# Attention phase: rescheduling the gathered-row ("eat") units, their flips and the ScalarE copies that drain them

A Trainium2 kernel in raw Bass, reviewed for correctness before it was run.

## The reference

~~~python
import numpy as np
import jax
import jax.numpy as jnp
def _softmax(x, axis=-1):
    return jax.nn.softmax(x, axis=axis)
def _gelu(x):
    return jax.nn.gelu(x, approximate=True)
def _silu(x):
    return jax.nn.silu(x)
def _sigmoid(x):
    return jax.nn.sigmoid(x)
def _layernorm(x, axis=-1, eps=1e-05):
    m = jnp.mean(x, axis=axis, keepdims=True)
    v = jnp.var(x, axis=axis, keepdims=True)
    return (x - m) / jnp.sqrt(v + eps)
def _scatter_add(tgt, idx, src, axis=0):
    return tgt.at[idx].add(src)
def _segment_sum(src, seg, n):
    return jax.ops.segment_sum(src, seg, n)
kernel_name = 'mk_audio_tower_d1_tok_audfeat256_r4_81ca60'
def setup_inputs(seed: int=0):
    np.random.seed(seed)
    _w = jnp.asarray
    def _rec_inputs():
        import jax
        import jax.numpy as jnp
        _rk = jax.random.key(seed)
        x = 7.22013e-05 + 1.00017 * jax.random.normal(jax.random.fold_in(_rk, 1), (16, 750, 64), jnp.float32)
        return x
    x = _rec_inputs()
    def _L0_tok_setup():
        import jax, jax.numpy as jnp
        import numpy as np
        B, T, D = (8, 1024, 64)
        N_RECUR = 2
        TW = 15
        STRIDE = 2
        key = jax.random.key(seed)
        ks = jax.random.split(key, 8)
        glorot = (2.0 / (D + D)) ** 0.5
        X = jax.random.normal(ks[0], (B, T, D), dtype=jnp.float32)
        W_in = jax.random.normal(ks[1], (N_RECUR, D, D), dtype=jnp.float32) * glorot
        b_in = jax.random.normal(ks[2], (N_RECUR, D), dtype=jnp.float32) * 0.05
        W_out = jax.random.normal(ks[3], (N_RECUR, D, D), dtype=jnp.float32) * glorot
        b_out = jax.random.normal(ks[4], (N_RECUR, D), dtype=jnp.float32) * 0.05
        core_diag = jnp.ones((D,), dtype=jnp.float32)
        conv_filter = jax.random.normal(ks[5], (TW,), dtype=jnp.float32) * (2.0 / (TW + 1)) ** 0.5
        return {'X': X, 'W_in': W_in, 'b_in': b_in, 'W_out': W_out, 'b_out': b_out, 'core_diag': core_diag, 'conv_filter': conv_filter, 'stride': STRIDE}
    _L0_tok_all = _L0_tok_setup()
    _L0_tok_in = {k: v for k, v in _L0_tok_all.items() if k in ('W_in', 'b_in', 'W_out', 'b_out', 'core_diag', 'conv_filter')}
    del _L0_tok_all
    def _L0_attn_setup():
        import jax, jax.numpy as jnp
        import numpy as np
        B, S, D = (32, 512, 64)
        LN_EPS = 1e-05
        def layer_norm(x, g, b):
            mu = jnp.mean(x, axis=-1, keepdims=True)
            var = jnp.mean(jnp.square(x - mu), axis=-1, keepdims=True)
            return (x - mu) * jax.lax.rsqrt(var + LN_EPS) * g + b
        def gru_scan(x, w_ih, w_hh, b_ih, b_hh):
            H = w_hh.shape[1]
            xp = jnp.einsum('bsd,hd->bsh', x, w_ih) + b_ih
            xp = jnp.swapaxes(xp, 0, 1)
            h0 = jnp.zeros((x.shape[0], H), x.dtype)
            def step(h, xt):
                gh = h @ w_hh.T + b_hh
                r = jax.nn.sigmoid(xt[:, :H] + gh[:, :H])
                z = jax.nn.sigmoid(xt[:, H:2 * H] + gh[:, H:2 * H])
                n = jnp.tanh(xt[:, 2 * H:] + r * gh[:, 2 * H:])
                h_new = (1.0 - z) * n + z * h
                return (h_new, h_new)
            _, ys = jax.lax.scan(step, h0, xp)
            return jnp.swapaxes(ys, 0, 1)
        key = jax.random.key(seed)
        ks = jax.random.split(key, 16)
        s = 1.0 / np.sqrt(D)
        u = lambda k, shape: jax.random.uniform(k, shape, jnp.float32, -s, s)
        return {'x': jax.random.normal(ks[0], (B, S, D), jnp.float32), 'ln_g': jnp.ones((D,), jnp.float32), 'ln_b': jnp.zeros((D,), jnp.float32), 'fwd_w_ih': u(ks[1], (3 * D, D)), 'fwd_w_hh': u(ks[2], (3 * D, D)), 'fwd_b_ih': u(ks[3], (3 * D,)), 'fwd_b_hh': u(ks[4], (3 * D,)), 'rev_w_ih': u(ks[5], (3 * D, D)), 'rev_w_hh': u(ks[6], (3 * D, D)), 'rev_b_ih': u(ks[7], (3 * D,)), 'rev_b_hh': u(ks[8], (3 * D,)), 'gate_w': u(ks[9], (D, 2 * D)), 'gate_b': u(ks[10], (D,)), 'out_w': u(ks[11], (D, D)), 'out_b': u(ks[12], (D,))}
    _L0_attn_all = _L0_attn_setup()
    _L0_attn_in = {k: v for k, v in _L0_attn_all.items() if k in ('ln_g', 'ln_b', 'fwd_w_ih', 'fwd_w_hh', 'fwd_b_ih', 'fwd_b_hh', 'rev_w_ih', 'rev_w_hh', 'rev_b_ih', 'rev_b_hh', 'gate_w', 'gate_b', 'out_w', 'out_b')}
    del _L0_attn_all
    def _L0_ffn_setup():
        import jax, jax.numpy as jnp
        import numpy as np
        DIM = 64
        HEADS = 8
        NUM_KEYS = 64
        NUM_KV = NUM_KEYS ** 2
        PK_TOPK = 16
        FINAL_TOPK = 16
        DIM_KEY = DIM // 2
        P = 2
        def _pk(x, Wq_pk, pk_keys):
            b, n, _ = x.shape
            q = (x @ Wq_pk).reshape(b, n, P, HEADS, DIM_KEY).transpose(2, 0, 1, 3, 4)
            sim = jnp.einsum('pbnhd,pkhd->pbnhk', q, pk_keys)
            scores, idx = jax.lax.top_k(sim, PK_TOPK)
            idx0 = idx[0]
            idx1 = idx[1] * NUM_KEYS
            index = (idx0[..., :, None] + idx1[..., None, :]).reshape(b, n, HEADS, PK_TOPK * PK_TOPK)
            score = (scores[0][..., :, None] + scores[1][..., None, :]).reshape(b, n, HEADS, PK_TOPK * PK_TOPK)
            final_scores, pk_idx = jax.lax.top_k(score, FINAL_TOPK)
            final_indices = jnp.take_along_axis(index, pk_idx, axis=-1)
            final_scores = jax.nn.softmax(final_scores, axis=-1)
            return (final_scores, final_indices)
        key = jax.random.key(seed)
        ks = jax.random.split(key, 7)
        b, n = (2, 256)
        std = 0.02
        x = jax.random.normal(ks[0], (b, n, DIM), dtype=jnp.float32)
        Wq_pk = jax.random.normal(ks[1], (DIM, P * HEADS * DIM_KEY), dtype=jnp.float32) * std
        pk_keys = jax.random.normal(ks[2], (P, NUM_KEYS, HEADS, DIM_KEY), dtype=jnp.float32) * std
        Wq = jax.random.normal(ks[3], (DIM, HEADS * DIM), dtype=jnp.float32) * std
        keys_table = jax.random.normal(ks[4], (NUM_KV * HEADS, DIM), dtype=jnp.float32) * std
        values_table = jax.random.normal(ks[5], (NUM_KV * HEADS, DIM), dtype=jnp.float32) * std
        Wo = jax.random.normal(ks[6], (DIM * HEADS, DIM), dtype=jnp.float32) * std
        return {'x': x, 'Wq_pk': Wq_pk, 'pk_keys': pk_keys, 'Wq': Wq, 'keys_table': keys_table, 'values_table': values_table, 'Wo': Wo}
    _L0_ffn_all = _L0_ffn_setup()
    _L0_ffn_in = {k: v for k, v in _L0_ffn_all.items() if k in ('Wq_pk', 'pk_keys', 'Wq', 'keys_table', 'values_table', 'Wo')}
    del _L0_ffn_all
    return {'x': x, 'L0_tok_W_in': _L0_tok_in['W_in'], 'L0_tok_b_in': _L0_tok_in['b_in'], 'L0_tok_W_out': _L0_tok_in['W_out'], 'L0_tok_b_out': _L0_tok_in['b_out'], 'L0_tok_core_diag': _L0_tok_in['core_diag'], 'L0_tok_conv_filter': _L0_tok_in['conv_filter'], 'L0_attn_ln_g': _L0_attn_in['ln_g'], 'L0_attn_ln_b': _L0_attn_in['ln_b'], 'L0_attn_fwd_w_ih': _L0_attn_in['fwd_w_ih'], 'L0_attn_fwd_w_hh': _L0_attn_in['fwd_w_hh'], 'L0_attn_fwd_b_ih': _L0_attn_in['fwd_b_ih'], 'L0_attn_fwd_b_hh': _L0_attn_in['fwd_b_hh'], 'L0_attn_rev_w_ih': _L0_attn_in['rev_w_ih'], 'L0_attn_rev_w_hh': _L0_attn_in['rev_w_hh'], 'L0_attn_rev_b_ih': _L0_attn_in['rev_b_ih'], 'L0_attn_rev_b_hh': _L0_attn_in['rev_b_hh'], 'L0_attn_gate_w': _L0_attn_in['gate_w'], 'L0_attn_gate_b': _L0_attn_in['gate_b'], 'L0_attn_out_w': _L0_attn_in['out_w'], 'L0_attn_out_b': _L0_attn_in['out_b'], 'L0_ffn_Wq_pk': _L0_ffn_in['Wq_pk'], 'L0_ffn_pk_keys': _L0_ffn_in['pk_keys'], 'L0_ffn_Wq': _L0_ffn_in['Wq'], 'L0_ffn_keys_table': _L0_ffn_in['keys_table'], 'L0_ffn_values_table': _L0_ffn_in['values_table'], 'L0_ffn_Wo': _L0_ffn_in['Wo']}
def reference(x, L0_tok_W_in, L0_tok_b_in, L0_tok_W_out, L0_tok_b_out, L0_tok_core_diag, L0_tok_conv_filter, L0_attn_ln_g, L0_attn_ln_b, L0_attn_fwd_w_ih, L0_attn_fwd_w_hh, L0_attn_fwd_b_ih, L0_attn_fwd_b_hh, L0_attn_rev_w_ih, L0_attn_rev_w_hh, L0_attn_rev_b_ih, L0_attn_rev_b_hh, L0_attn_gate_w, L0_attn_gate_b, L0_attn_out_w, L0_attn_out_b, L0_ffn_Wq_pk, L0_ffn_pk_keys, L0_ffn_Wq, L0_ffn_keys_table, L0_ffn_values_table, L0_ffn_Wo):
    import jax
    import jax.numpy as jnp
    def _L0_tok_ref(X, W_in, b_in, W_out, b_out, core_diag, conv_filter, stride):
        import jax, jax.numpy as jnp
        import numpy as np
        B, T, D = (8, 1024, 64)
        N_RECUR = 2
        TW = 15
        STRIDE = 2
        out = X
        for i in range(W_in.shape[0]):
            out = jnp.tanh(out @ W_in[i] + b_in[i])
        out = jnp.abs(core_diag)[None, None, :] * out * out
        n = W_out.shape[0]
        for i in range(n):
            out = jnp.tanh(out @ W_out[n - 1 - i] + b_out[n - 1 - i])
        tw = conv_filter.shape[0]
        pad = tw // 2
        out = jnp.pad(out, ((0, 0), (pad, pad), (0, 0)))
        d = out.shape[-1]
        kernel = jnp.broadcast_to(conv_filter[:, None, None], (tw, 1, d))
        out_pool = jax.lax.conv_general_dilated(out, kernel, window_strides=(stride,), padding='VALID', dimension_numbers=('NWC', 'WIO', 'NWC'), feature_group_count=d)
        return out_pool
    def _L0_attn_ref(x, ln_g, ln_b, fwd_w_ih, fwd_w_hh, fwd_b_ih, fwd_b_hh, rev_w_ih, rev_w_hh, rev_b_ih, rev_b_hh, gate_w, gate_b, out_w, out_b):
        import jax, jax.numpy as jnp
        import numpy as np
        B, S, D = (32, 512, 64)
        LN_EPS = 1e-05
        def layer_norm(x, g, b):
            mu = jnp.mean(x, axis=-1, keepdims=True)
            var = jnp.mean(jnp.square(x - mu), axis=-1, keepdims=True)
            return (x - mu) * jax.lax.rsqrt(var + LN_EPS) * g + b
        def gru_scan(x, w_ih, w_hh, b_ih, b_hh):
            H = w_hh.shape[1]
            xp = jnp.einsum('bsd,hd->bsh', x, w_ih) + b_ih
            xp = jnp.swapaxes(xp, 0, 1)
            h0 = jnp.zeros((x.shape[0], H), x.dtype)
            def step(h, xt):
                gh = h @ w_hh.T + b_hh
                r = jax.nn.sigmoid(xt[:, :H] + gh[:, :H])
                z = jax.nn.sigmoid(xt[:, H:2 * H] + gh[:, H:2 * H])
                n = jnp.tanh(xt[:, 2 * H:] + r * gh[:, 2 * H:])
                h_new = (1.0 - z) * n + z * h
                return (h_new, h_new)
            _, ys = jax.lax.scan(step, h0, xp)
            return jnp.swapaxes(ys, 0, 1)
        residual = x
        xn = layer_norm(x, ln_g, ln_b)
        fwd_out = gru_scan(xn, fwd_w_ih, fwd_w_hh, fwd_b_ih, fwd_b_hh)
        rev_out = gru_scan(xn[:, ::-1], rev_w_ih, rev_w_hh, rev_b_ih, rev_b_hh)[:, ::-1]
        g = jax.nn.sigmoid(jnp.concatenate([fwd_out, rev_out], axis=-1) @ gate_w.T + gate_b)
        combined = g * fwd_out + (1.0 - g) * rev_out
        out = combined @ out_w.T + out_b
        return out + residual
    def _L0_ffn_ref(x, Wq_pk, pk_keys, Wq, keys_table, values_table, Wo):
        import jax, jax.numpy as jnp
        import numpy as np
        DIM = 64
        HEADS = 8
        NUM_KEYS = 64
        NUM_KV = NUM_KEYS ** 2
        PK_TOPK = 16
        FINAL_TOPK = 16
        DIM_KEY = DIM // 2
        P = 2
        def _pk(x, Wq_pk, pk_keys):
            b, n, _ = x.shape
            q = (x @ Wq_pk).reshape(b, n, P, HEADS, DIM_KEY).transpose(2, 0, 1, 3, 4)
            sim = jnp.einsum('pbnhd,pkhd->pbnhk', q, pk_keys)
            scores, idx = jax.lax.top_k(sim, PK_TOPK)
            idx0 = idx[0]
            idx1 = idx[1] * NUM_KEYS
            index = (idx0[..., :, None] + idx1[..., None, :]).reshape(b, n, HEADS, PK_TOPK * PK_TOPK)
            score = (scores[0][..., :, None] + scores[1][..., None, :]).reshape(b, n, HEADS, PK_TOPK * PK_TOPK)
            final_scores, pk_idx = jax.lax.top_k(score, FINAL_TOPK)
            final_indices = jnp.take_along_axis(index, pk_idx, axis=-1)
            final_scores = jax.nn.softmax(final_scores, axis=-1)
            return (final_scores, final_indices)
        b, n, d = x.shape
        q = (x @ Wq).reshape(b, n, HEADS, DIM) * DIM ** (-0.5)
        kv_scores, indices = _pk(x, Wq_pk, pk_keys)
        offsets = jnp.arange(HEADS, dtype=indices.dtype) * NUM_KV
        ind = indices + offsets[None, None, :, None]
        k = jnp.einsum('bnhk,bnhkd->bnhd', kv_scores, keys_table[ind])
        v = jnp.einsum('bnhk,bnhkd->bnhd', kv_scores, values_table[ind])
        sim = jnp.einsum('bihd,bjhd->bhij', q, k)
        neg = -jnp.finfo(sim.dtype).max
        causal = jnp.tril(jnp.ones((n, n), dtype=bool))
        sim = jnp.where(causal, sim, neg)
        attn = jax.nn.softmax(sim, axis=-1)
        out = jnp.einsum('bhij,bjhd->bhid', attn, v)
        out = out.transpose(0, 2, 1, 3).reshape(b, n, HEADS * DIM)
        return out @ Wo
    h = _L0_tok_ref(x, L0_tok_W_in, L0_tok_b_in, L0_tok_W_out, L0_tok_b_out, L0_tok_core_diag, L0_tok_conv_filter, 2)
    h = h + _L0_attn_ref(_layernorm(h, axis=-1), L0_attn_ln_g, L0_attn_ln_b, L0_attn_fwd_w_ih, L0_attn_fwd_w_hh, L0_attn_fwd_b_ih, L0_attn_fwd_b_hh, L0_attn_rev_w_ih, L0_attn_rev_w_hh, L0_attn_rev_b_ih, L0_attn_rev_b_hh, L0_attn_gate_w, L0_attn_gate_b, L0_attn_out_w, L0_attn_out_b)
    h = h + _L0_ffn_ref(_layernorm(h, axis=-1), L0_ffn_Wq_pk, L0_ffn_pk_keys, L0_ffn_Wq, L0_ffn_keys_table, L0_ffn_values_table, L0_ffn_Wo)
    return h
_drawn_inputs = setup_inputs
def setup_inputs(seed=0):
    import zlib
    import numpy as np
    out = dict(_drawn_inputs(seed))
    spreads = {'L0_tok_core_diag': (1.0, 0.2), 'L0_attn_ln_g': (1.0, 0.6), 'L0_attn_ln_b': (0.0, 0.558)}
    factors = {'L0_attn_fwd_w_hh': 2.907,
     'L0_attn_fwd_b_ih': 5.897,
     'L0_attn_fwd_b_hh': 8.0,
     'L0_attn_rev_w_hh': 3.361,
     'L0_attn_rev_b_ih': 4.79,
     'L0_attn_rev_b_hh': 8.0,
     'L0_attn_gate_b': 8.0,
     'L0_ffn_Wq_pk': 8.0,
     'L0_ffn_pk_keys': 8.0,
     'L0_ffn_Wq': 64.0,
     'L0_ffn_keys_table': 64.0,
     'L0_ffn_values_table': 8.0,
     'L0_ffn_Wo': 8.0}
    for name, (base, spread) in spreads.items():
        noise = np.random.default_rng([zlib.crc32(name.encode()), seed]).standard_normal(out[name].shape)
        drawn = base * np.exp(spread * noise) if base else spread * noise
        out[name] = jnp.asarray(drawn.astype(out[name].dtype))
    for name, factor in factors.items():
        out[name] = (out[name] * factor).astype(out[name].dtype)
    return out
~~~

## The kernel before

This version passed the check below.

Parts that the change does not touch are left out, as marked.

~~~python
from contextlib import ExitStack
import numpy as np
import concourse.bass as bass
from concourse import mybir
ALU = mybir.AluOpType
ACT = mybir.ActivationFunctionType
AX_X = mybir.AxisListType.X
F32 = mybir.dt.float32
U32 = mybir.dt.uint32
U16 = mybir.dt.uint16
B, T_IN, D = 16, 750, 64
TAPS, STRIDE = 15, 2
T = (T_IN - 1) // STRIDE + 1
PAD = TAPS // 2
PAIRS = B // 2
H, K, NK = 8, 16, 64
TT = 125
NT = T // TT
BLK = T_IN // TT
EPS = 1e-5
LOWEST = -3.0e38
HIGHEST = 3.0e38
HK = H * K
SEGMENTS = []
# ... lines 25 to 30 left out
CAND = sum(na * nb for _, na, nb in SEGMENTS)
GROUP = 16
RING = 3
GH = 4
DH = H - GH
CH = 2
ALLD = DH + CH
LASTC = NT - 1
GATHER_HEADS = [GH] * LASTC + [GH - CH]
TOKENS = [HK // (n * K) for n in GATHER_HEADS]
APART = [(TT - 1) // n for n in TOKENS]
PAIR_ROWS = APART[0] + 1
UNITS = [(c, range(t, min(t + GROUP, APART[c] + 1))) for c in range(NT) for t in range(0, APART[c] + 1, GROUP)]
NU = len(UNITS)
PLACES = [u % RING for u in range(NU - 1)] + [1]
REUSED = [next(d for d in range(1, NU) if PLACES[(u - d) % NU] == PLACES[u]) for u in range(NU)]
EATEN = [sum(c <= last for c, _ in UNITS) for last in range(NT)]
GATHERS = sum(len(ts) for _, ts in UNITS)
ROWS_BEFORE = [sum(len(ts) for k, ts in UNITS if k < c) for c in range(NT)]
CHUNKS = NK * NK // 128
HALF = CHUNKS // 2
CORNER = DH * HALF
STEPS = CORNER + HALF // 2
PIECE = 8
SLOTS = 4
PIECES = 4 * DH + HALF // 2
PIECE_USED = [4 * (i + 1) if i < 4 * DH else CORNER + (i - 4 * DH + 1) for i in range(PIECES)]
PARTS = 2 * DH + 2
FIRST_PACED = 54
HEADS = NT * H
LEN = 15
CODE = 2 * K
ROWCODE = GH * NK * NK
FIELDS = [
# ... lines 65 to 67 left out
EARLY = [
# ... lines 69 to 72 left out
HALVES = [("pick", CHUNKS * 128), ("moves", 16 * 128), ("drop", 2 * 128), ("ident", 128), ("place", 2 * ALLD * K)]
WIDTH = sum(w for _, w in FIELDS)
EARLY_WIDTH = sum(w for _, w in EARLY)
HALVES_WIDTH = sum(w for _, w in HALVES)
V_BTOK, V_CORE, V_LNG, V_LNB, V_FILT = 0, 4, 5, 6, 7
V_GATEB = V_FILT + TAPS
V_OUTB = V_GATEB + 1
V_EPS = V_OUTB + 1
V_SIGN = V_EPS + 1
# ... lines 82 to 87 left out
def build(nc, x, pack, early, halves, table, dense, corner, keycodes, minus, out):
    hu = nc.dram_tensor("rows_in", (2, B, D, T), F32).ap()
    with ExitStack() as ctx:
        cst = ctx.enter_context(nc.sbuf_tensor("cst", [128, WIDTH], F32))
        keymat = ctx.enter_context(nc.sbuf_tensor("keymat", [D + ALLD, 1024], F32))
        ps = ctx.enter_context(nc.psum_tensor("ps", [128, 8, 512], F32))
        col = fields(cst, FIELDS)
        with ExitStack() as until_mix:
            hist = until_mix.enter_context(nc.sbuf_tensor("hist", [128, T, B], F32))
            resall = until_mix.enter_context(nc.sbuf_tensor("resall", [128, PAIRS, T], F32))
            with ExitStack() as until_gru:
                def sb(name, shape):
                    return until_gru.enter_context(nc.sbuf_tensor(name, shape, F32))
# ... lines 101 to 110 left out
def token_mixer(nc, x, packs, csts, col, core, steps, resall, ps):
    vec = col["vecs"]
    with ExitStack() as ctx:
        def sb(name, shape):
            return [ctx.enter_context(nc.sbuf_tensor(f"{name}{u}", shape, F32)) for u in range(2)]
        def sem(name):
            return [ctx.enter_context(nc.semaphore(f"a_{name}{u}")) for u in range(2)]
# ... lines 118 to 129 left out
        s_cst, s_setup = (ctx.enter_context(nc.semaphore(n)) for n in ("a_consts_loaded", "a_setup_done"))
# ... lines 131 to 149 left out
        def _(pe):
# ... lines 151 to 158 left out
            with pe.Fori(0, PAIRS // 2) as g:
# ... lines 160 to 177 left out
                for u in range(2):
                    pe.wait_ge(s_th[u], g * 4 + 3)
                    for half in range(2):
                        out_ = bank[u][half]
                        nc.tensor.matmul(out_[0:TT, 0:384], col["ones"][0:1], col["lastbias"][0:1], start=True, stop=False)
                        for k in range(3):
# ... lines 184 to 187 left out
                for u in range(2):
                    pe.wait_ge(s_th[u], g * 4 + 4)
                    for c in range(3):
                        parts = [k for k in range(4) if 0 <= 2 * c + k - 1 < BLK]
                        for k in parts:
                            last = nc.tensor.matmul(bank[u][2][0:TT, c * 128:(c + 1) * 128], conv[0:TT, k, :],
                                                    hin[u][:, 2 * c + k - 1, :], start=(k == parts[0]), stop=(k == parts[-1]))
                    last.then_inc(s_cv[u], 1)
                for u in range(2):
                    pe.wait_ge(s_r[u], g + 1)
                    for c in range(3):
                        last = nc.tensor.transpose(bank[u][3][:, c * TT:(c + 1) * TT],
                                                   res[u][:, 2 * c:2 * c + 2].rearrange("p a d -> p (a d)"), col["ident"][0:TT, 0:TT])
                    last.then_inc(s_rt[u], 1)
                for u in range(2):
                    pe.wait_ge(s_n2[u], g + 1)
                    for c in range(3):
                        last = nc.tensor.transpose(bank[u][0][:, c * TT:(c + 1) * TT],
                                                   twice[u][:, 2 * c:2 * c + 2].rearrange("p a d -> p (a d)"), col["ident"][0:TT, 0:TT])
                    last.then_inc(s_nt[u], 1)
# ... lines 208 to 293 left out
def gru(nc, col, steps, states, ps):
    N = 2 * B
    FIRST = 8
    FILL, BUSY_FILL, IDLE_FILL = 8, 7, 11
    chunks = T // LEN
    assert chunks * LEN == T and chunks % 2 == 1
    with ExitStack() as ctx:
        def sb(name, shape, dt=F32):
            return ctx.enter_context(nc.sbuf_tensor(name, shape, dt))
        def sem(name):
            return ctx.enter_context(nc.semaphore(name))
# ... lines 305 to 323 left out
        BIAS_LINKS = 11
# ... lines 325 to 336 left out
        def pairs(q, j, count=1):
            bank, at = (4 + 2 * q, j) if j < FIRST else (5 + 2 * q, j - FIRST)
            return ps[0:64, bank, at * 2 * N:(at + count) * 2 * N]
        @block.tensor
        def _(pe):
# ... lines 342 to 442 left out
def turn_and_fold(nc, col, states, hist, keymat, ps):
    with nc.semaphore("b_key_product") as s_mm, nc.semaphore("b_copied") as s_cp, nc.Block() as block:
# ... lines 445 to 460 left out
def mix(nc, col, hist, resall, hu, ps):
    vec = col["vecs"]
    with ExitStack() as ctx:
        def sb(name, shape):
            return ctx.enter_context(nc.sbuf_tensor(name, shape, F32))
        def sem(name):
            return ctx.enter_context(nc.semaphore(name))
# ... lines 468 to 559 left out
                if 0 <= i - 3 < PAIRS:
                    p = i - 3
                    dve.wait_ge(s_sd, p + 1)
                    nc.vector.reciprocal(sd[:, p % 2, :], sd[:, p % 2, :]).then_inc(s_r, 1)
                    dve.wait_ge(s_r, p + 1)
                    dve.wait_ge(s_c, p + 1)
                    nc.vector.tensor_tensor(uu[:, p, :], cen[:, p, :], sd[:, p % 2, :], ALU.mult).then_inc(s_u, 1)
QUARTER = 4
def by_groups(name, count, each):
    return [(f"{name}_{at}", each * QUARTER) for at in range(0, count, QUARTER)]
SLICES = [
    *by_groups("max", 2 * H, 0.128), *by_groups("where", 2 * H, 0.2), *by_groups("strike", 2 * H, 0.2),
    *by_groups("next", 2 * H, 0.128), *by_groups("nwhere", 2 * H, 0.2), ("lists", 0.9), ("cand", 0.95), ("cand_rows", 0.85),
    *by_groups("best", H, 0.12), ("bwhere", 0.8), *by_groups("bstrike", H, 0.18), *by_groups("bnext", H, 0.12), ("blast", 1.55),
    ("exponents", 0.8), ("counts", 1.8), ("miss_0", 1.25), ("fold_0", 1.2), ("miss_1", 1.25), ("fold_1", 1.2),
    ("miss_2", 1.25), ("weights", 1.0), ("fold_2", 1.2), ("miss_3", 1.25), ("fold_3", 1.2), ("miss_4", 1.25), ("fold_4", 1.2),
    ("miss_5", 1.25), ("fold_5", 1.2), ("found", 1.6),
    ("away_0", 1.85), ("near_0", 1.8), ("away_1", 1.85), ("near_1", 1.8),
    ("ready", 0.5), ("sums", 0.2),
]
LATE = [
    ("miss_3", 1.25), ("fold_3", 1.2), ("miss_4", 1.25), ("fold_4", 1.2), ("miss_5", 1.25), ("fold_5", 1.2), ("found_b", 0.9),
    ("miss_0", 1.25), ("fold_0", 1.2), ("miss_1", 1.25), ("fold_1", 1.2), ("found_c", 0.6),
    ("away_0", 1.85), ("near_0", 1.8), ("index", 0.4),
]
def slices(c):
    gone = {"miss_0", "fold_0", "miss_1", "fold_1", "sums"} if c < LASTC else {name for name, _ in LATE} | {"away_1", "near_1", "ready"}
    return [(name, 0.4 if name == "found" and c == LASTC else cost) for name, cost in SLICES if name not in gone]
ITEMS = [(h, c) for h in (7, 0, 1, 2, 3, 4, 5, 6) for c in range(NT)]
OLD = 5 * NT
STEP = 3.32
SIM_AT = [2 + m * 8 // 3 for m in range(len(ITEMS))]
TURN_AT = [at + 4 for at in SIM_AT]
QUERY_IN = {4: (6, 36), 6: (10, 52), 0: (26, STEPS - 3), 2: (44, STEPS - 3)}
VALUE_IN = {h: (SIM_AT[3 * k] - 2, SIM_AT[3 * k] + 3) for k, h in enumerate((7, 0, 1, 2, 3, 4, 5, 6))}
EAT_IN = [(at, at + 3) for at in (0, 5, 10, 14, 20, 27, 34, 41, 49, 56)]
FLIP_AFTER = 2
AHEAD = 4
SCORE_AT = 3
LATE_TURN_AT = 9
PART_IN = {1: (3, 9), 2: (17, 24), 3: (33, 40), 4: (42, 54), 0: (56, 62)}
def places():
    dve, act, bank = {}, {}, ({}, {})
    vector = [1.2 if p >= CORNER else 0.9 for p in range(STEPS + 8)]
    tensor = [2.6 if p >= CORNER else 3.2 if p % HALF == 0 else 2.25 if p % 8 == 0 else 1.95 for p in range(STEPS + 8)]
    def slot(which, earliest, key, cost):
        at = earliest
        while at in bank[which]:
            at += 1
        bank[which][at] = key
        tensor[at] += cost
        return at
    def lightest(whiches, window, key, cost):
        begin, end, open_ = *window, []
        while not open_:
            open_ = [(tensor[at], at, which) for at in range(begin, end + 1) for which in whiches if at not in bank[which]]
            end += 1
        _, at, which = min(open_)
        bank[which][at] = key
        tensor[at] += cost
        return at
    score = [max(slot(0, SCORE_AT, ("score", 0), 0.87), slot(1, SCORE_AT, ("score2", 0), 0.87))]
    dve["turned", LASTC] = slot(1, LATE_TURN_AT, ("late", LASTC), 0.25) + 1
    for m, (h, c) in enumerate(ITEMS):
        at = slot(0, SIM_AT[m], ("sim", m), 0.28 + 0.2 * c)
        vector[at + 1] += 0.26 + 0.1 * c
        vector[at + 3] += 0.15
        at = slot(1, TURN_AT[m], ("turn_probs", m), 0.12 * (c + 1))
        tensor[at + 1] += 0.22 * (c + 1)
    for h in (1, 2, 3, 4, 0):
        begin, end = PART_IN[h]
        for half in range(2):
            free = [at for at in range(begin, end + 5) if at not in bank[half] and at + 1 not in bank[half]]
            at = min((at for at in free if at <= max(end, free[0])), key=lambda at: tensor[at] + 0.05 * at)
            bank[half][at] = bank[half][at + 1] = ("part", 2 * h + half)
            begin = at + 1
            tensor[at] += 0.65
            vector[at + 2] += 0.55
# ... lines 638 to 647 left out
        spent = max(spent, room[earliest])
        dve[key] = max(p for p in range(STEPS) if room[p] <= spent + 0.5 * cost)
        spent += cost
    for name, cost in LATE:
        put((name, LASTC), cost, 0)
        here = dve[name, LASTC]
        if name == "found_b":
            slot(1, here + 1, ("rank_b", LASTC), 0.25)
        if name == "found_c":
            slot(1, here + 1, ("rank_c", LASTC), 0.15)
        if name == "index":
            assert here < LATE_TURN_AT
    spend(dve["turned", LASTC], 2.4)
    for c in range(NT):
        for name, cost in slices(c):
            earliest = {"max_0": score[c] + 2, "weights": act.get(("exp", c), 0) + 1,
                        "ready": act.get(("log", c), 0) + 1, "sums": act.get(("log", c), 0) + 1}.get(name, 0)
            put((name, c), cost, earliest)
            here = dve[name, c]
            if name == "nwhere_12" and c + 1 < NT:
                score.append(max(slot(0, here + 1, ("score", c + 1), 0.87), slot(1, here + 1, ("score2", c + 1), 0.87)))
            if name == "exponents":
                act["exp", c] = here + 1
            if name == "weights":
                act["log", c] = here + 1
            if name == "found":
                slot(1, here + 1, ("rank", c), 0.3)
            if name == "ready":
                at = slot(1, here + 1, ("turn", c), 0.36)
                dve["turned", c] = at + 1
                spend(dve["turned", c], 1.8)
            if name == "sums":
                slot(1, here + 1, ("turn", c), 0.2)
    for h in (7, 0, 1, 2, 3, 4, 5, 6):
        lightest((0,), VALUE_IN[h], ("value", h), 0.73)
    for u in range(NU):
        at = lightest((0, 1), EAT_IN[u], ("eat", u), 0.066 * len(UNITS[u][1]))
        lightest((0, 1), (at + FLIP_AFTER, at + FLIP_AFTER + 1), ("flip", u), 0.13)
    for h in (4, 6, 0, 2):
        lightest((0,), QUERY_IN[h], ("query", h), 0.73)
    units = [{key: at for at, key in sorted(bank[which].items(), reverse=True)} for which in range(2)]
    return dve, act, units
def present(key, kind):
    name, i = key
    front = name in ("score", "score2", "rank", "turn") or name == "part" and i < 2
    if kind == "prologue":
        return front
    if name in ("rank_b", "rank_c", "late"):
        return kind != "epilogue"
    if kind == "epilogue":
        return name in ("sim", "turn_probs") and i < OLD or name == "value" and i in (7, 0, 1, 2, 3)
    if front:
        return kind != "last"
    if kind == "first":
        return not (name in ("sim", "turn_probs") and i < OLD or name == "value" and i in (7, 0, 1, 2, 3))
    return True
def ordinals(units):
    tables = []
    for first in units:
        table = {}
        for kind in ("prologue", "first", "mid", "last", "epilogue"):
            keys = [key for key, at in sorted(first.items(), key=lambda x: x[1]) if present(key, kind)]
            table[kind] = {key: i + 1 for i, key in enumerate(keys)}
        tables.append(table)
    return tables
def attention(nc, cst, keymat, halves, table, dense, corner, keycodes, minus, hu, out, ps):
    ident = cst["ident"]
    dve_at, act_at, units = places()
    order = ordinals(units)
    size = [{kind: len(table[kind]) for kind in table} for table in order]
    assert max(dve_at.values()) < STEPS and max(max(first.values()) for first in units) < STEPS - 1
    assert all(units[1]["turn", c] >= max(at for first in units for (name, u), at in first.items() if name == "eat" and UNITS[u][0] == c)
               for c in range(LASTC))
    query_order = {h: i for i, h in enumerate(sorted(range(0, H, 2), key=lambda h: units[0]["query", h]))}
    value_order = {h: i for i, h in enumerate(sorted(range(H), key=lambda h: units[0]["value", h]))}
    with ExitStack() as ctx:
        BF16 = mybir.dt.bfloat16
        def sb(name, shape, dt=F32):
            return ctx.enter_context(nc.sbuf_tensor(name, shape, dt))
        def sem(name):
            return ctx.enter_context(nc.semaphore(name))
# ... lines 729 to 775 left out
        probT = sb("probT", [TT, 2, T])
        mx = sb("mx", [TT, 3, len(ITEMS)])
        osb = sb("osb", [TT, NT, D])
        flat_wmat = wmat[:].rearrange("p t e -> p (t e)")
# ... lines 780 to 803 left out
        block = ctx.enter_context(nc.Block())
        def run(eng, front, promote, begin, step):
            for p in range(STEPS):
                front(p, "prologue", 0, 0)
            begin(0, "prologue")
            def batch(n, kind):
                for p in range(STEPS):
# ... lines 811 to 836 left out
        def items(at, p, kind):
            return [m for m in range(len(ITEMS)) if at[m] == p and present(("sim", m), kind)]
        def count(n, m):
            return n * len(ITEMS) + (m - OLD)
        def here(which, p, kind):
            return [key for key, at in units[which].items() if at == p and present(key, kind)]
        def settle(eng):
# ... lines 844 to 847 left out
        def _(sp):
# ... lines 849 to 858 left out
            def batch(n, kind):
# ... lines 860 to 865 left out
                for i in range(PIECES):
                    if i == 11 and kind != "first":
                        store(n)
                    if not (kind == "last" and i + SLOTS >= PIECES):
                        sp.wait_ge(s_main, n * STEPS + PIECE_USED[i])
                        piece((i + SLOTS) % PIECES)
# ... lines 872 to 882 left out
        def _(pool):
# ... lines 884 to 889 left out
            def gathers(n, paced):
                i = 0
                for u, (c, ts) in enumerate(UNITS):
                    if ts[0] == 0:
                        pool.wait_ge(s_fT, n * NT + (c + 1))
# ... lines 895 to 916 left out
        def _(pe):
# ... lines 918 to 923 left out
            def free(which, kind, n, key):
                if not (kind == "prologue" and order[which][kind][key] == 1):
                    pe.wait_ge(s_empty[which], emptied(which, kind, n, key, before=1))
            def front(p, kind, b, f0):
                n = b - 1
                for which in range(2):
                    for key in here(which, p, kind):
                        name, c = key
                        f = f0 + c
# ... lines 933 to 957 left out
            def exponent(n, p):
# ... lines 959 to 961 left out
                if p == AHEAD:
                    pe.wait_ge(s_cur, n + 1)
                if not (isinstance(n, int) and n == 0 and p == 0):
                    pe.wait_ge(s_ex, n * STEPS + p)
                u = u_front if p < AHEAD else u_dense
# ... lines 967 to 997 left out
            def ranks(n, p, kind):
                if p == HALF:
                    pe.wait_ge(s_empty[1], emptied(1, kind, n, ("rank_b", LASTC)))
                if p == CORNER:
                    pe.wait_ge(s_empty[1], emptied(1, kind, n, ("rank_c", LASTC)))
                if not (isinstance(n, int) and n == 0 and p == 0):
                    pe.wait_ge(s_w, n * STEPS + p)
                rank = rank_front if p < AHEAD else rank_dense
# ... lines 1006 to 1032 left out
            def gathered(u, kind, n):
                c, ts = UNITS[u]
                which = 0 if ("eat", u) in units[0] else 1
                free(which, kind, n, ("eat", u))
                if ts[0] == 0:
                    pe.wait_ge(s_fT, n * NT + (c + 1))
                place = PLACES[u]
                landed = [16 * sum(len(UNITS[v][1]) for v in range(upto + 1) if PLACES[v] == place) for upto in (u, NU - 1)]
                pe.wait_ge(s_g[place], n * landed[1] + landed[0])
                size_ = len(ts)
                for r in range(4):
                    for j in range(4):
# ... lines 1045 to 1050 left out
            def flip(u, kind, n):
                which = 0 if ("flip", u) in units[0] else 1
                free(which, kind, n, ("flip", u))
                summed_in = 0 if ("eat", u) in units[0] else 1
                pe.wait_ge(s_empty[summed_in], emptied(summed_in, kind, n, ("eat", u)))
                nc.tensor.transpose(ps[:, 5 + which, 0:128], summed[:, u % 2, :], ident).then_inc(s_fl, 1)
            def late_ranks(name, kind, n):
# ... lines 1058 to 1116 left out
            def ready(b, kind):
                pe.wait_ge(s_row, b * 16 + 16)
                pe.wait_ge(s_um, b * LASTC + LASTC)
                pe.wait_ge(s_empty[1], emptied(1, kind, b - 1, ("turn", LASTC)))
            def begin(b, kind):
                ready(b, kind)
                exponent(b, 0)
                ranks(b, 0, kind)
            def step(p, kind, n):
                following = (n, p + 1) if p + 1 < STEPS else (n + 1, 0)
                dense = kind != "epilogue" and not (kind == "last" and p + 1 == STEPS)
                if dense:
                    if p + 1 == STEPS:
# ... lines 1130 to 1135 left out
                if dense:
                    ranks(*following, kind)
                for name, i in here(0, p, kind) + here(1, p, kind):
                    if name == "sim":
                        sim(i, kind, n)
# ... lines 1141 to 1152 left out
                    if name == "flip":
                        flip(i, kind, n)
                    if name == "eat":
                        gathered(i, kind, n)
                for m in items(TURN_AT, p - 1, kind):
                    weigh(m, kind, n)
            run(pe, front, nothing, begin, step)
        @block.scalar
        def _(act):
            def part_high(i, n):
# ... lines 1163 to 1165 left out
                before = n * STEPS + (used[h] + 8 * half + 9 - half if h < DH else 0)
                if not (isinstance(before, int) and before <= 0):
                    act.wait_ge(s_X, before)
                dst = piece_of(parts, i)
# ... lines 1170 to 1175 left out
            def front(p, kind, b, f0):
                n = b - 1
                for key in here(0, p - 1, kind) + here(1, p - 1, kind):
                    if key[0] == "part" and key[1] < 2:
                        part_high(key[1], n)
                for key in here(0, p - 3, kind) + here(1, p - 3, kind):
                    if key[0] == "part" and key[1] < 2:
                        part_middle(key[1], kind, n)
                flat = sc[:].rearrange("p g k -> p (g k)")
                for key in here(0, p - 1, kind) + here(1, p - 1, kind):
                    name, c = key
                    f = f0 + c
                    if name == "score":
                        act.wait_ge(s_fs, f + 1)
                        if not is_first(f, 1):
                            act.wait_ge(s_fk, f)
                        nc.scalar.copy(flat[:, 0:512], ps[0:TT, 5, :]).then_inc(s_empty[0], 1)
                    if name == "score2":
                        act.wait_ge(s_fs2, f + 1)
                        if not is_first(f, 1):
                            act.wait_ge(s_fk, f)
                        nc.scalar.copy(flat[:, 512:1024], ps[0:TT, 6, :]).then_inc(s_empty[1], 1)
# ... lines 1198 to 1234 left out
            def exponentials(n, p):
                act.wait_ge(s_X, n * STEPS + (p + 1))
                if not (isinstance(n, int) and n == 0 and p < 2):
                    act.wait_ge(s_w, n * STEPS + (p - 1))
                wide = T if p < CORNER else 2 * CH * TT
# ... lines 1240 to 1246 left out
            def gathered(u, n):
                which = 0 if ("eat", u) in units[0] else 1
                act.wait_ge(s_rf, n * NU + (u + RING + 1))
                if not (isinstance(n, int) and n == 0 and u < 2):
                    act.wait_ge(s_fl, n * NU + (u - 1))
                nc.scalar.copy(summed[:, u % 2, :], ps[:, 5 + which, 0:2 * D]).then_inc(s_empty[which], 1)
            def flipped(u, n):
                c, ts = UNITS[u]
                which = 0 if ("flip", u) in units[0] else 1
                act.wait_ge(s_fl, n * NU + (u + 1))
                heads, tokens, apart = GATHER_HEADS[c], TOKENS[c], APART[c]
                t0, t1 = ts[0], min(ts[-1] + 1, apart)
                src = ps[:, 5 + which, 0:len(ts) * 8].rearrange("p (t s h) -> p s h t", s=tokens, h=heads)
                done = None
                for s in range(tokens):
# ... lines 1262 to 1272 left out
            def softmax(m, kind, n):
                J = (ITEMS[m][1] + 1) * TT
                act.wait_ge(s_empty[0], emptied(0, kind, n, ("sim", m)))
                if not (kind == "first" and m < OLD + 2):
                    act.wait_ge(s_tp, count(n, m) - 1)
                nc.scalar.activation(prob[:, m % 2, 0:J], sm[:, m % 2, 0:J], ACT.Exp, bias=mx[:, 0, m:m + 1], scale=-1.0,
                                     accum_out=mx[:, 1, m:m + 1]).then_inc(s_e, 1)
            def normalise(m, n):
                J = (ITEMS[m][1] + 1) * TT
                act.wait_ge(s_ri, count(n, m) + 1)
                nc.scalar.activation(prob[:, m % 2, 0:J], prob[:, m % 2, 0:J], ACT.Copy, scale=mx[:, 2, m:m + 1]).then_inc(s_pn, 1)
            def turn_probs(m, n):
                J = (ITEMS[m][1] + 1) * TT
                act.wait_ge(s_tp, count(n, m) + 1)
                nc.scalar.copy(probT[:, m % 2, 0:J], ps[0:TT, 6, 0:J]).then_inc(s_empty[1], 1)
            def step(p, kind, n):
                if kind != "epilogue":
                    exponentials(n, p)
                if p % HALF == 1 and not (kind == "first" and p == 1) and not (kind == "epilogue" and p > 1):
                    dense_head(p // HALF - 1, n)
                for m in items(TURN_AT, p, kind):
                    normalise(m, n)
                for m in items(SIM_AT, p - 2, kind):
                    softmax(m, kind, n)
                for name, i in here(0, p - 1, kind) + here(1, p - 1, kind):
                    if name == "part" and i >= 2:
                        part_high(i, n)
                for name, i in here(0, p - 3, kind) + here(1, p - 3, kind):
                    if name == "part" and i >= 2:
                        part_middle(i, kind, n)
                for name, i in here(0, p - 1, kind) + here(1, p - 1, kind):
                    if name in ("rank_b", "rank_c"):
                        late_ranks(name, n)
                    if name == "query":
                        query(i, n)
                    if name == "value":
                        value(i, n)
                    if name == "turn_probs":
                        turn_probs(i, n)
                    if name == "flip":
                        flipped(i, n)
                for name, i in here(0, p - 1, kind) + here(1, p - 1, kind):
                    if name == "eat":
                        gathered(i, n)
                if p == TURN_AT[OLD - 1] + 2 and kind != "first":
                    act.wait_ge(s_o, n)
                    act.wait_ge(s_out, n * 16)
                    nc.scalar.copy(osb[:].rearrange("p c d -> p (c d)"), ps[0:TT, 7, 0:NT * D]).then_inc(s_osb, 1)
                if p == STEPS - 2:
                    for which in range(2):
                        meals = [key for key in units[which] if key[0] == "flip"]
                        act.wait_ge(s_empty[which], emptied(which, kind, n, max(meals, key=lambda key: units[which][key])))
                    nc.scalar.copy(kvT[:, 0:GH - CH, LASTC * TT:T], kvg[:, 0:GH - CH, LASTC * TT:T])
                    nc.scalar.copy(kvT[:, 0:GH, 0:LASTC * TT], kvg[:, :, 0:LASTC * TT]).then_inc(s_kg, 1)
            nc.scalar.preload_act_table_set("natural_log_exp_and_others")
            run(act, front, promote, nothing, step)
        @block.vector
        def _(dve):
            nc.vector.nop().then_inc(s_acc, 1)
            nc.vector.nop().then_inc(s_out, 16)
            nc.vector.memset(mz[:], 0.0)
            nc.vector.memset(kpart[0:64, :, :, 1, :], 0.0).then_inc(s_kdup, 1)
            side0 = keymat[0:64, (H - ALLD) * NK:H * NK].rearrange("p (h k) -> p h k", h=ALLD)
            side1 = keymat[0:64, (2 * H - ALLD) * NK:2 * H * NK].rearrange("p (h s k) -> p h s k", h=ALLD, s=2)
            nc.vector.tensor_copy(kdup[0:64], side0.unsqueeze(2).broadcast_to([64, ALLD, 2, NK])).then_inc(s_kdup, 1)
            nc.vector.tensor_copy(kpart[0:64, :, :, 0, :], side1).then_inc(s_kdup, 1)
            nc.vector.tensor_copy(kpart[0:64, :, :, 2, :], side1)
            nc.vector.tensor_copy(kpart[0:64, :, :, 3, :], side1).then_inc(s_kdup, 1)
            dve.wait_ge(s_half, 16)
            dve.wait_ge(s_code, 16)
            nc.vector.nop().then_inc(s_fd, 1)
            LINKS = [38, 38, 44]
            links = [0]
            def part_left(i, n):
                h, half = i // 2, i % 2
                dve.wait_ge(s_hi, n * PARTS + ((PARTS if h == 0 else 0) + i + 1))
                src = piece_of(parts, i)[64:128]
                wide = src.shape[1]
# ... lines 1351 to 1356 left out
            def front(p, kind, b, f0):
                n = b - 1
                for key in here(0, p - 2, kind) + here(1, p - 2, kind):
                    if key[0] == "part" and key[1] < 2:
                        part_left(key[1], n)
                for key in here(0, p - 4, kind) + here(1, p - 4, kind):
                    if key[0] == "part" and key[1] < 2:
                        part_low(key[1], n)
                for c in range(NT):
# ... lines 1366 to 1368 left out
                    if c < LASTC and dve_at["turned", c] == p:
                        dve.wait_ge(s_um, b * LASTC + (c + 1))
                        if not is_first(f0 + c, NT):
                            dve.wait_ge(s_rf, b * NU + (EATEN[c] - NU + RING))
                        turned(c)
            def late(p, kind, n):
# ... lines 1375 to 1377 left out
                if dve_at["turned", LASTC] == p:
                    dve.wait_ge(s_lt, n + 1)
                    if not is_first(n, 1):
                        dve.wait_ge(s_rf, n * NU + RING)
                    turned(LASTC)
# ... lines 1383 to 1395 left out
            def front_slice(name, c, kind, b):
# ... lines 1397 to 1530 left out
                if name[:5] == "fold_":
                    h = int(name[5])
                    linked()
                    link(nc.vector.tensor_tensor(miss[:, :, :, 0:8], miss[:, :, :, 0:8], miss[:, :, :, 8:16], ALU.min))
                    linked()
                    link(nc.vector.tensor_tensor(miss4[:, h], miss[:, :, :, 0:4], miss[:, :, :, 4:8], ALU.min))
                if name in ("found", "found_b", "found_c"):
                    lo, hi = {"found": (d0, ALLD) if c < LASTC else (CH, CH + 1), "found_b": (CH + 1, ALLD), "found_c": (0, CH)}[name]
                    linked()
                    pairs = miss4[:, lo:hi].rearrange("p h s k a -> p (h s k) a")
                    link(nc.vector.tensor_tensor(pairs[:, :, 0:2], pairs[:, :, 0:2], pairs[:, :, 2:4], ALU.min))
                    linked()
                    if name != "found_c" and not is_first(f, 1):
                        dve.wait_ge(s_rk, f)
                    if name != "found_b" and not is_first(b, 1):
                        dve.wait_ge(s_rk2, b * 2)
                    nc.vector.tensor_tensor(found[:, lo:hi].rearrange("p h s k -> p (h s k)").unsqueeze(2), pairs[:, :, 0:1], pairs[:, :, 1:2],
                                            ALU.min).then_inc(s_eq if name == "found" else s_eq2, 1)
                if name == "weights":
                    dve.wait_ge(s_fexp, f + 1)
# ... lines 1551 to 1567 left out
                if name[:5] == "near_":
                    h = 2 * int(name[5])
                    linked()
                    link(nc.vector.tensor_reduce(idxf[:, h:h + 2, :], away[:], AX_X, ALU.min))
                if name in ("ready", "index"):
                    linked()
# ... lines 1574 to 1587 left out
            def mask(m, kind, n):
                c = ITEMS[m][1]
                J = (c + 1) * TT
                dve.wait_ge(s_s, count(n, m) + 1)
                if not (kind == "first" and m < OLD + 2):
                    dve.wait_ge(s_e, count(n, m) - 1)
                settle(dve)
                nc.vector.tensor_tensor_reduce(sm[:, m % 2, 0:J], ps[0:TT, 5, 0:J], cst["causal"][0:TT, T - c * TT:T + TT],
                                               1.0, HIGHEST, ALU.add, ALU.min, mx[:, 0, m:m + 1]).then_inc(s_empty[0], 1)
            def invert(m, n):
                dve.wait_ge(s_e, count(n, m) + 1)
                nc.vector.reciprocal(mx[:, 2, m:m + 1], mx[:, 1, m:m + 1]).then_inc(s_ri, 1)
            def step(p, kind, n):
                if kind != "epilogue":
                    weight(n, p)
                for name, i in here(0, p - 2, kind) + here(1, p - 2, kind):
                    if name == "part" and i >= 2:
                        part_left(i, n)
                for name, i in here(0, p - 4, kind) + here(1, p - 4, kind):
                    if name == "part" and i >= 2:
                        part_low(i, n)
# ... lines 1609 to 1615 left out
def kernel(**inputs):
# ... lines 1617 to 1628 left out
    args = [nc.dram_tensor(name, a.shape, mybir.dt.from_np(a.dtype), kind="ExternalInput").ap()
            for name, a in arrays.items()]
    result = nc.dram_tensor("out_dram", (B, T, D), F32, kind="ExternalOutput").ap()
# ... lines 1632 to 1634 left out
def pack_constants(inputs):
# ... lines 1636 to 1677 left out
    f["lastbias"] = low(np.tile(w["tok_b_out"][0], 6)[None])
# ... lines 1679 to 1722 left out
    g = {"drop": drop.reshape(128, 2 * 128), "pick": pick.reshape(128, CHUNKS * 128), "moves": moves.reshape(128, 16 * 128),
         "ident": np.eye(128, dtype=np.float32),
         "place": np.broadcast_to(np.concatenate([np.tile(np.arange(K), ALLD), np.full(ALLD * K, K)]).astype(np.float32), (128, 2 * ALLD * K))}
# ... lines 1726 to 1735 left out
~~~

## The change

The change gives ScalarE one more step before it copies a gathered sum out of PSUM, so that it does not stall on a matmul group that has only just been issued. The matching transpose moves from two steps after the group to three. The placement of the "eat" units now prefers a step whose successor in the same PSUM bank is empty, because the bank stays occupied for one step longer.

~~~diff
--- before.py
+++ after.py
@@ -592,9 +592,9 @@
 TURN_AT = [at + 4 for at in SIM_AT]
 QUERY_IN = {4: (6, 36), 6: (10, 52), 0: (26, STEPS - 3), 2: (44, STEPS - 3)}
 VALUE_IN = {h: (SIM_AT[3 * k] - 2, SIM_AT[3 * k] + 3) for k, h in enumerate((7, 0, 1, 2, 3, 4, 5, 6))}
 EAT_IN = [(at, at + 3) for at in (0, 5, 10, 14, 20, 27, 34, 41, 49, 56)]
-FLIP_AFTER = 2
+FLIP_AFTER = 3
 AHEAD = 4
 SCORE_AT = 3
 LATE_TURN_AT = 9
 PART_IN = {1: (3, 9), 2: (17, 24), 3: (33, 40), 4: (42, 54), 0: (56, 62)}
@@ -680,9 +680,13 @@
                 slot(1, here + 1, ("turn", c), 0.2)
     for h in (7, 0, 1, 2, 3, 4, 5, 6):
         lightest((0,), VALUE_IN[h], ("value", h), 0.73)
     for u in range(NU):
-        at = lightest((0, 1), EAT_IN[u], ("eat", u), 0.066 * len(UNITS[u][1]))
+        begin, end = EAT_IN[u]
+        open_ = [(tensor[at] + (1.0 if at + 1 in bank[which] else 0.0), at, which) for at in range(begin, end + 2) for which in range(2) if at not in bank[which]]
+        _, at, which = min(open_)
+        bank[which][at] = ("eat", u)
+        tensor[at] += 0.066 * len(UNITS[u][1])
         lightest((0, 1), (at + FLIP_AFTER, at + FLIP_AFTER + 1), ("flip", u), 0.13)
     for h in (4, 6, 0, 2):
         lightest((0,), QUERY_IN[h], ("query", h), 0.73)
     units = [{key: at for at, key in sorted(bank[which].items(), reverse=True)} for which in range(2)]
@@ -1310,9 +1314,9 @@
                     if name == "turn_probs":
                         turn_probs(i, n)
                     if name == "flip":
                         flipped(i, n)
-                for name, i in here(0, p - 1, kind) + here(1, p - 1, kind):
+                for name, i in here(0, p - 2, kind) + here(1, p - 2, kind):
                     if name == "eat":
                         gathered(i, n)
                 if p == TURN_AT[OLD - 1] + 2 and kind != "first":
                     act.wait_ge(s_o, n)
~~~

## The check

The check is the build for the chip, then a run in the instruction-level simulator with its race detector on. The run must end, and the outputs must be finite and agree with the reference within bounds. The ways it can end:

A. it passes
B. a data race: two accesses to the same memory (SBUF, PSUM or DRAM) that nothing orders, a PSUM bank conflict among them
C. a semaphore race: a wait that different increments can meet, or an increment or clear that is not ordered with a wait and can change what the wait sees
D. deadlock or hang: instructions wait on each other for ever, whether the build finds the cycle, the simulator stops, or the run times out
E. NaN or inf turns up in an output or on the way
F. wrong values: finite, but they differ from the reference by more than the check allows
G. a read of memory that was never written or still holds another tile's data, or an access out of bounds
H. the build refuses the kernel: no space, an operand or instruction that the hardware rules do not allow, or a check of the builder such as low-precision accumulation
I. the chip stops the program with an error

## The review, before the run

**What orders the two banks.** Units use PSUM bank 5 (`which` 0) or 6 (`which` 1). Before each write, PE's `free` waits until every earlier unit of that bank has been emptied: `pe.wait_ge(s_empty[which], emptied(..., before=1))`. This protects the data, so a badly placed unit produces a wait, not a race.

**The new ScalarE order.** In step p, ScalarE first handles `query`, `value`, `turn_probs` and `flip` from `here(..., p - 1)`. Only afterwards does it call `gathered` for `here(..., p - 2)`. Take an eat at step a, with a ScalarE-drained unit X at a+1 in the same bank:
- PE cannot write X until `gathered` increments `s_empty`.
- ScalarE in step a+2 waits for X before it reaches `gathered`.

Each then waits on the other. The Trainium skill's PSUM page says ScalarE's queue is strict FIFO, so the later copy cannot overtake. In the old code the eat was drained in step a+1, ahead of X's turn, and no such cycle existed.

**Does placement exclude that?** The new search only adds `1.0 if at + 1 in bank[which]`. That is a preference, so placement has to be traced.
- `SIM_AT` is 2, 4, 7, 10, 12, 15, 18, 20… in bank 5. `TURN_AT` is 6, 8, 11, 14, 16, 19, 22, 24… in bank 6.
- Part 3 takes 12–13 of bank 6, and value 0 takes 13 of bank 5.
- The DVE budget helper is partly hidden. Taking `room` as cumulative spare time, `nwhere_12` of tile 0 lands at 15, so `score` 1 is at 16 in bank 5 and `score2` 1 at 17 in bank 6.

Eats in order:
- u=0: step 1, bank 6. Step 2 there is empty, and the flip goes to 5.
- u=1: step 8, bank 5. Flip at 11.
- u=2: both choices are penalised. Step 14 in bank 5 costs 2.07+1 and step 10 in bank 6 costs 2.23+1, so it takes 14. Its successor is `sim` at 15, which VectorE drains; PE stalls but gets through. Flip at 18, bank 6.
- u=3, range 14–18: only two slots are open. Bank 5 step 17 costs 3.26+1 = 4.26. Bank 6 step 15 costs 2.85+1 = 3.85. It takes step 15 of bank 6, and step 16 of bank 6 holds `("turn_probs", 4)`.

**The cycle.** PE step 16 must write `turn_probs` 4 into bank 6 and waits for eat 3 to be emptied. ScalarE step 17 reaches `turn_probs(4)` first, at `act.wait_ge(s_tp, count(n, m) + 1)`. The `gathered(3, n)` call that would release PE stands in the following loop. Item 4 is below `OLD`, so it is absent in the "first" batch and present from the next one.

**Further exposure.**
- Queries are placed after the eats by `lightest`, which has no successor check. Eat 4 goes to step 24 of bank 5, and step 25 is among the cheapest open slots for a query, which would give the same cycle in the first batch.
- Eat 6 has only steps 36 and 37 of bank 6, the second directly before `turn_probs` 12 at 38.

Exact slots depend on the hidden helper, but several places are exposed.

**Checked and found safe.**
- Counts: `gathered` and `flip` still run once per unit. `ordinals` rebuilds the expected counts from the new placement.
- Tail: the last eat is at most 60 and `STEPS` is 72, so `p - 2` never drops one.
- `summed[:, u % 2]`: `gathered` still waits on `s_fl` for flip u-2, and `flip` waits for its own eat to be emptied.
- Build assertion on `("turn", c)`: turns fall near 31 and 53, after eats bounded by 18 and 45.
- `open_` is not empty for the units traced (0–6).
- ScalarE `exponentials` at a+2 needs PE's `exponent` for a+2, which PE issues at the start of step a+1, before the blocked unit.
- Shapes, dtypes, arithmetic and initialisation are untouched.

The place that deserves least trust is the `p - 2` drain loop standing after the `p - 1` loop, combined with a soft placement penalty.

Chances: A 6%, B 1%, C 1%, D 88%, E 0.5%, F 1%, G 0.5%, H 1.5%, I 0.5%.

Forecast: D

## The result

The version deadlocked.

~~~text
DeadlockException: Deadlock detected!
simulate(): machine quiescent with 5 timeline(s) still parked — deadlock:
  core 0 I-12636: parked on SemWait { wait: SyncWait { sync_type: semaphore, id: 197, ant_name: Some("d_rank_sum"), wait_mode: sem_ge_imm, wait_value: Some(28), wait_reg: None }, receive_overhead_ns: 11 }
  core 0 I-3028: parked on SemWait { wait: SyncWait { sync_type: semaphore, id: 200, ant_name: Some("d_product"), wait_mode: sem_ge_imm, wait_value: Some(28), wait_reg: None }, receive_overhead_ns: 0 }
  core 0 I-3651: parked on SemWait { wait: SyncWait { sync_type: semaphore, id: 223, ant_name: Some("c_row_slots_used"), wait_mode: sem_ge_imm, wait_value: Some(9), wait_reg: None }, receive_overhead_ns: 8 }
  core 0 I-5203: parked on SemWait { wait: SyncWait { sync_type: semaphore, id: 202, ant_name: Some("c_bank5_emptied"), wait_mode: sem_ge_imm, wait_value: Some(12), wait_reg: None }, receive_overhead_ns: 12 }
  core 0 I-9660: parked on SemWait { wait: SyncWait { sync_type: semaphore, id: 177, ant_name: Some("d_part_product"), wait_mode: sem_ge_imm, wait_value: Some(6), wait_reg: None }, receive_overhead_ns: 4 }
  Core 0: PE waits for ACT, ACT waits for PE.
  The program has branches, so an instruction said to be still to come may never run.
  Core 0: PE is stuck at I-5203 (EventSemaphore, just before kernel.py:923): c_bank5_emptied (Sem202) is 11 and must be >= 12. ACT I-9664 (Activation, kernel.py:1273) would add 1, but comes 3 instructions after I-9660, where ACT is stuck; 147 more instructions would add to it.
  Core 0: ACT is stuck at I-9660 (EventSemaphore, just before kernel.py:1174): d_part_product (Sem177) is 5 and must be >= 6. PE I-5207 (Matmult, kernel.py:923) would add 1, but comes 3 instructions after I-5203, where PE is stuck; 24 more instructions would add to it.
  Core 0: SP is stuck at I-3028 (DMACopy, kernel.py:858): d_product (Sem200) is 25 and must be >= 28. PE I-5213 (Matmult, kernel.py:923) would add 1, but comes 7 instructions after I-5203, where PE is stuck; 190 more instructions would add to it.
  Core 0: DVE is stuck at I-12636 (EventSemaphore, just before kernel.py:1590): d_rank_sum (Sem197) is 27 and must be >= 28. PE I-5216 (Matmult, kernel.py:923) would add 1, but comes 9 instructions after I-5203, where PE is stuck; 188 more instructions would add to it.
  Core 0: PL is stuck at I-3651 (EventSemaphore, just before kernel.py:912): c_row_slots_used (Sem223) is 8 and must be >= 9. PE I-5280 (Matmult, kernel.py:923) would add 1, but comes 58 instructions after I-5203, where PE is stuck; 24 more instructions would add to it.
~~~

## The repair

A later version passed the same check. Against the failing version:

~~~diff
--- before.py
+++ after.py
@@ -1288,18 +1288,21 @@
             def turn_probs(m, n):
                 J = (ITEMS[m][1] + 1) * TT
                 act.wait_ge(s_tp, count(n, m) + 1)
                 nc.scalar.copy(probT[:, m % 2, 0:J], ps[0:TT, 6, 0:J]).then_inc(s_empty[1], 1)
             def step(p, kind, n):
                 if kind != "epilogue":
                     exponentials(n, p)
                 if p % HALF == 1 and not (kind == "first" and p == 1) and not (kind == "epilogue" and p > 1):
                     dense_head(p // HALF - 1, n)
+                for name, i in here(0, p - 2, kind) + here(1, p - 2, kind):
+                    if name == "eat":
+                        gathered(i, n)
                 for m in items(TURN_AT, p, kind):
                     normalise(m, n)
                 for m in items(SIM_AT, p - 2, kind):
                     softmax(m, kind, n)
                 for name, i in here(0, p - 1, kind) + here(1, p - 1, kind):
                     if name == "part" and i >= 2:
                         part_high(i, n)
                 for name, i in here(0, p - 3, kind) + here(1, p - 3, kind):
                     if name == "part" and i >= 2:
@@ -1309,21 +1312,18 @@
                         late_ranks(name, n)
                     if name == "query":
                         query(i, n)
                     if name == "value":
                         value(i, n)
                     if name == "turn_probs":
                         turn_probs(i, n)
                     if name == "flip":
                         flipped(i, n)
-                for name, i in here(0, p - 2, kind) + here(1, p - 2, kind):
-                    if name == "eat":
-                        gathered(i, n)
                 if p == TURN_AT[OLD - 1] + 2 and kind != "first":
                     act.wait_ge(s_o, n)
                     act.wait_ge(s_out, n * 16)
                     nc.scalar.copy(osb[:].rearrange("p c d -> p (c d)"), ps[0:TT, 7, 0:NT * D]).then_inc(s_osb, 1)
                 if p == STEPS - 2:
                     for which in range(2):
                         meals = [key for key in units[which] if key[0] == "flip"]
                         act.wait_ge(s_empty[which], emptied(which, kind, n, max(meals, key=lambda key: units[which][key])))
                     nc.scalar.copy(kvT[:, 0:GH - CH, LASTC * TT:T], kvg[:, 0:GH - CH, LASTC * TT:T])
~~~

## Which parts matter

Each of these was run through the same check:

- only the part of the repair at lines 1297 to 1297 (from `for m in items(TURN_AT, p, kind):`) of the failing version: failed with a data race ("RaceCondition: Single-core race (core 0) / WRITE(summed) without proper synchronization with prior op WRITE(summed) which is Activation instruction #1270, but this WRITE is only synchronized with Activation instructions through #1268. / Prior Instruction I-9532 : ACT TensorCopy wait:S[c_row_slots_used]>=4 out=[dt.float32@summed_set:[[256, 128], [1, 128]]] in=[dt.float32@ps_set+3072:[[4096, 128], [1, 128]]]  update:S[c_bank6_emptied]++1")
- only the part of the repair at lines 1318 to 1320 (from `for name, i in here(0, p - 2, kind) + here(1, p - 2, kind):`) of the failing version: deadlocked, as before

## Why

**The lines.** The change moved ScalarE's drain of an eat one step later: `for name, i in here(0, p - 2, kind) + here(1, p - 2, kind):`. It left that loop behind every wait in `step` on units of step p-1. PE cannot write the next unit in the same bank until the eat is drained, and ScalarE waits for step p-1 units before it drains.

**Locating the stop.**
- `d_part_product` is 5 and must reach 6. The prologue supplies parts 0 and 1, and the first batch supplies 2, 3, 4 and 5 in that order, so the missing product is part 5 of the first batch.
- `places()` puts part 5 in bank 6 at step 25. From step 22 on, `turn_probs` holds 22, 24 and 27 of that bank, so 25–26 is the first free pair.
- `part_high` runs for `p - 1`, so ScalarE is in step 26. `d_rank_sum` at 27 fits this: PE has issued `ranks` 0 to 26, the last of them in step 25 before its units.
- `c_row_slots_used` is 8. It starts at `RING` = 3, so eats 0 to 4 have run. Eat 4 is searched in steps 20 to 24. In bank 5 only 24 can be open, because sims hold 20 and 23 and part 4 holds 21–22.

**Code order.** PE step 24 issues eat 4 in bank 5. PE step 25 goes through `here(0, p, kind) + here(1, p, kind)`: first a bank 5 unit, whose `free` wants `c_bank5_emptied` >= 12, then part 5 in bank 6. ScalarE step 26 goes through `exponentials`, then `part_high` for part 5, then the drains of step 25 units, and only then `gathered` for step 24.

So PE waits for eat 4's drain. ScalarE waits for part 5's product, which PE has behind that wait. The drain stands later in the same ScalarE step. SP, DVE and Pool wait on later PE instructions and are victims.

**The tool's pointer.** I-9664 (kernel.py:1273) is not `gathered`, whose copy falls on line 1256 by count. It is the next bank 5 increment in ScalarE's program, and `gathered` stands after the step 25 drains. So it is most likely the drain of the blocked unit itself. That unit is probably a query: the sims and values near step 25 are absent from the first batch, and a flip does not use the matmul helper at line 923. The drain's definition and the rest of `places()` are left out, so this and eat 4's bank are inferred.

**The repair.** It moves the same loop, unchanged, to just after `exponentials` and `dense_head`. Up to that drain, ScalarE's step 26 then needs from PE only work issued before the blocked unit: the exponent of step 26, the eat of step 24, and flip 2, for which `gathered` waits on `s_fl`. It drains the eat, PE goes on, and part 5 follows. This is a cure: it restores on ScalarE PE's issue order between an eat and the units of the next step. The one-step delay, `FLIP_AFTER = 3` and the new placement all stay, so none of them is wrong by itself. The placement decides whether and where the cycle closes. Its penalty is soft, and it cannot see queries, which are placed afterwards.

**The two parts.** Both are needed, because they form one move.
- Inserting alone calls `gathered` twice per unit. The race is on `summed`. The prior write waits for `c_row_slots_used` >= 4 and reads `ps_set+3072`, which is eat 0 in bank 6. That run stops long before step 25, so it does not show whether the deadlock is gone.
- Deleting alone leaves no `gathered` call in `step`. The eats are never drained and the run deadlocks again.

**Not settled.** Whether other places, such as the eat 3 and `turn_probs` case, would also have locked. The run never reached them.

## On a chip

It would hang on a chip as well: the wait follows from program order and semaphore counts in the code, and the Trainium skill's "PSUM — Partial Sum Buffer" page says ScalarE's queue is strict FIFO, so the later copy cannot overtake. The page "Debugging Trainium Hangs" names unsatisfiable semaphore waits as a cause of hangs. No chip run is shown.

## The review in hindsight

The review chose D and named the cause. The deciding step was to set the two engines' orders side by side: "PE cannot write X until `gathered` increments `s_empty`" against "ScalarE in step a+2 waits for X before it reaches `gathered`". It then refused to take the placement penalty as a guarantee.

Its second case fits the run: "Eat 4 goes to step 24 of bank 5, and step 25 is among the cheapest open slots for a query, which would give the same cycle in the first batch." The counters point to those steps.

Two points are loose, though neither is wrong. It led with eat 3 and `turn_probs` 4, which by its own words is absent from the first batch, so the query case had to lock first. It also described ScalarE as waiting for X itself, which holds by program order. In the run ScalarE parked earlier, in `part_high`, on part 5, which PE issues after X in the same step. The printed order of ScalarE's loops, with part 5 placed at step 25, would have shown that a unit behind X in the same PE step, if ScalarE waits for it before `gathered`, closes the cycle too, even where ScalarE does not drain X.

## What to carry to other kernels

When a drain is moved a step later, write out both engines' order for two neighbouring steps. The drain must stand before any wait on the write that needs that buffer, and before any wait on work that the producer issues after that write. A placement rule that only prefers a free neighbour does not exclude the cycle, least of all when units placed later ignore the rule. In a deadlock report, the next instruction that would add to a semaphore need not be the one that empties the buffer: find the holder from the counts and the code order.
